# A change to a kernel

A Trainium2 kernel in raw Bass. Each change is traced through the code before it is run; then its result is given, and at the end why.

## The inputs

From the reference program:

~~~python
kernel_name = 'mk_macaron_d1_jaxref_r8_1e36f4'
~~~

The reference program's inputs, by name, type and shape:

~~~text
L0_attn_x: float32 [8, 512, 128]
L0_attn_Q: float32 [16, 64, 128]
L0_attn_K: float32 [16, 64, 128]
L0_attn_VO: float32 [16, 128, 128]
L0_ffn_qweights: int32 [6, 128, 128]
L0_ffn_scales: float32 [6, 128, 8]
L0_ffn_biases: float32 [6, 128]
L0_ffn_lora_a: float32 [6, 32, 128]
L0_ffn_lora_b: float32 [6, 128, 32]
L0_ffn_ln_gamma: float32 [3, 128]
L0_ffn_ln_beta: float32 [3, 128]
~~~

## The kernel

This version passes the check below. Parts that the changes do not touch are left out, as marked.

~~~python
import concourse.bass as bass
from concourse import mybir
from contextlib import ExitStack
F32 = mybir.dt.float32
F16 = mybir.dt.float16
I32 = mybir.dt.int32
ALU = mybir.AluOpType
ACT = mybir.ActivationFunctionType
AX = mybir.AxisListType
RMAX = bass.bass_isa.ReduceOp.max
def macaron(nc, x_d, q_d, k_d, vo_d, qw_d, sc_d, bias_d, la_d, lb_d, gam_d, bet_d, out_d):
    B, T, D = x_d.shape
    H = vo_d.shape[0]
    R = q_d.shape[1] // H
    NL = qw_d.shape[1]
    NB = NL // 2
    G = sc_d.shape[0]
    LR = la_d.shape[0]
    TT = T // 128
    NT = B * TT
    SG = B // 2
    GT = SG * TT
    NH = B * H
    RW = D + 1
    LN_EPS = 1e-5
    MAGIC = float(0x5F3759DF)
    EXPONENT = 0x7F800000
    ONE_BITS2 = float(254 << 23)
    QK_TOP = 2.0 ** -4
    VO_CLAMP = 2.0 ** 14
    ctx = ExitStack()
    with ctx:
        def sb(name, shape, dt=F32):
            return ctx.enter_context(nc.sbuf_tensor(name, shape, dt))
        def sem(name):
            return ctx.enter_context(nc.semaphore(name))
# ... lines 37 to 74 left out
        work_a = sb("work_a", [128, B, T])
        work_b = sb("work_b", [128, B, T])
        xhat = work_a[:, :, :].rearrange("p b (t d) -> p (b t) d", d=D)
        pair_ops = sb("pair_ops", [128, 4, T], F16)
        RING = 4
        head_ops = sb("head_ops", [128, RING, 4, T], F16)
        q1 = head_ops[:, :, 0, :]
        q2 = head_ops[:, :, 1, :]
        k1 = head_ops[:, :, 2, :]
        k2 = head_ops[:, :, 3, :]
        mcol = sb("mcol", [128, 2, TT, 128], F16)
        p32 = work_b[:, :, :].rearrange("p (a t) n -> p a t n", a=2)
        p_hi = sb("p_hi", [128, 2, TT, T], F16)
        p_lo = sb("p_lo", [128, 2, TT, T], F16)
        y_hi = sb("y_hi", [128, T], F16)
        y_lo = sb("y_lo", [128, T], F16)
        rinv = sb("rinv", [128, TT])
        ps = ctx.enter_context(nc.psum_tensor("ps", [128, 8, 512], F32))
        bank = [ps[:, b, :] for b in range(B)]
        s_ps = [ps[:, 2 * a:2 * a + 2, :] for a in range(2)]
        y_ps = ps[:, 4, :]
        qj_ps = ps[:, 5, :]
        kj_ps = ps[:, 7, :]
# ... lines 98 to 108 left out
        prep_p = sem("prep_p")
# ... lines 110 to 128 left out
        xth_ready = sem("xth_ready")
        xsplit_done = sem("xsplit_done")
        out_sem = sem("out_sem")
        q_proj = sem("q_proj")
        k_proj = sem("k_proj")
        qh_ready = sem("qh_ready")
        ql_ready = sem("ql_ready")
        kh_ready = sem("kh_ready")
        kl_ready = sem("kl_ready")
        q2_spread = sem("q2_spread")
        spread_done = [sem("spread_even"), sem("spread_odd")]
        max_mm = sem("max_mm")
        max_red = sem("max_red")
        m_turned = sem("m_turned")
        m_ready = sem("m_ready")
        exp_done = sem("exp_done")
# ... lines 145 to 158 left out
        class Link:
            def __init__(self):
                self.base, self.n = 0, 0
            def __call__(self, eng, ins, alone=False):
# ... lines 163 to 168 left out
                else:
                    eng.wait_ge(vch, self.base + self.n)
        @block.sync
        def _(sp):
            xv = x_d.rearrange("b (n p) d -> p (b n) d", p=128)
            def load_x(b):
                sp.dma_start(x[:, b * TT:(b + 1) * TT, :], xv[:, b * TT:(b + 1) * TT, :]).then_inc(x_in[b], 16)
            for b in range(SG):
                load_x(b)
            sp.dma_start(qw[:, :, :], qw_d).then_inc(w_in, 16)
            sp.dma_start(la[:, :, :], la_d).then_inc(w_in, 16)
            sp.dma_start(lb[:, :, :], lb_d).then_inc(w_in, 16)
            sp.dma_start(bias[:, :], bias_d).then_inc(w_in, 16)
            sp.dma_start(gam[:, :], gam_d).then_inc(w_in, 16)
            sp.dma_start(bet[:, :], bet_d).then_inc(w_in, 16)
            for b in range(SG, B):
                load_x(b)
            sp.dma_start(qk32[:, 0, :], q_d).then_inc(a_in, 16)
            sp.dma_start(qk32[:, 1, :], k_d).then_inc(a_in, 16)
            sp.dma_start(vo32[:, :, :], vo_d.rearrange("h d e -> d h e")).then_inc(a_in, 16)
            sp.dma_start(vo_last[:, :, :], vo_d[:, D - 1, :].partition_broadcast(128)).then_inc(a_in, 16)
            def spread(ready, ring):
                def q_halves(e):
                    half = slice(64 * e, 64 * e + 64)
                    sp.dma_start(head_ops[0:64, ring + e, 0, :], pair_ops[half, 0, :]).then_inc(spread_done[e], 16)
                    sp.dma_start(head_ops[64:128, ring + e, 0, :], pair_ops[half, 0, :]).then_inc(spread_done[e], 16)
                def k_halves(e):
                    half = slice(64 * e, 64 * e + 64)
                    sp.dma_start(head_ops[0:64, ring + e, 2:4, :],
                                 pair_ops[half, 2:3, :].to_broadcast([64, 2, T])).then_inc(spread_done[e], 16)
                def lows(e):
                    half = slice(64 * e, 64 * e + 64)
                    sp.dma_start(head_ops[64:128, ring + e, 2, :], pair_ops[half, 3, :]).then_inc(spread_done[e], 16)
                    sp.dma_start(head_ops[0:64, ring + e, 1, :], pair_ops[half, 1, :]).then_inc(q2_spread, 16)
                sp.wait_ge(qh_ready, ready)
                q_halves(0)
                sp.wait_ge(kh_ready, ready)
                k_halves(0)
                sp.wait_ge(ql_ready, ready)
                sp.wait_ge(kl_ready, ready)
                lows(0)
                q_halves(1)
                k_halves(1)
                lows(1)
            sp.wait_ge(prep_p, 8)
            spread(1, 0)
            spread(2, 2)
            with sp.Fori(0, NH // 4 - 1) as i:
                used = [sp.to_reg(8 * i + 4 * (j + 1)) for j in range(2)]
                ready = [sp.to_reg(2 * i + (j + 3)) for j in range(2)]
                for j in range(2):
                    sp.wait_ge(s_done, used[j])
                    spread(ready[j], 2 * j)
            ov = out_d.rearrange("b (n p) d -> p (b n) d", p=128)
            for b in range(B):
                sp.wait_ge(x1_ready, B + b + 1)
                sp.dma_start(ov[:, b * TT:(b + 1) * TT, :], x[:, b * TT:(b + 1) * TT, :]).then_inc(out_sem, 16)
            sp.wait_ge(out_sem, 16 * B)
        @block.gpsimd
        def _(pool):
            pool.memset(ident[:, :], 0.0).then_inc(prep_p, 1)
            pool.memset(mean_mat[:, :], 1.0 / D).then_inc(consts, 1)
            pool.memset(ones_col[:, :], 1.0 / D).then_inc(consts, 1)
            pool.wait_ge(prep_p, 1)
            pool.affine_select(out=ident[:, :], in_=ident[:, :], compare_op=ALU.not_equal, fill=1.0,
                               base=0, pattern=[[-1, 128]], channel_multiplier=1).then_inc(consts, 1)
            pool.wait_ge(a_in, 16 * 4)
            pool.tensor_tensor(vo32[:, :, :], vo32[:, :, :], vo_last[:, :, :], ALU.subtract).then_inc(prep_p, 1)
            pool.memset(xn_hi[:, :, D - 1:D], 1.0).then_inc(prep_p, 1)
            pool.memset(xn_lo[:, :, D - 1:D], 0.0).then_inc(prep_p, 1)
            pool.memset(mcol[:, :, :, :], 0.0).then_inc(prep_p, 1)
            pool.wait_ge(prep_p, 5)
            pool.memset(head_ops[64:128, :, 1, :], 0.0).then_inc(prep_p, 1)
            pool.wait_ge(prep_p, 6)
            pool.memset(head_ops[64:128, :, 3, :], 0.0).then_inc(prep_p, 1)
            pool.wait_ge(prep_p, 7)
            pool.memset(head_ops[64:65, :, 3, :], 1.0).then_inc(prep_p, 1)
            pool.wait_ge(prep_v, 2)
            pool.wait_ge(prep_p, 8)
            pool.partition_all_reduce(pow2[:, 0:3], amax[:, 0:3], 128, RMAX).then_inc(prep_p, 1)
            pool.wait_ge(prep_a, 3)
            pool.wait_ge(prep_p, 9)
            pool.tensor_tensor(w_lo[:, :, :], qk32[:, :, :], w_hi[:, :, :], ALU.subtract).then_inc(prep_p, 1)
            pool.wait_ge(prep_a, 5)
            pool.tensor_tensor(vo_lo[:, :, :], vo32[:, :, :], vo_hi[:, :, 0:D], ALU.subtract).then_inc(prep_p, 1)
            def xn_low(b):
                tiles = slice(b * TT, (b + 1) * TT)
                pool.wait_ge(xnh_ready, b + 1)
                pool.tensor_tensor(xn_lo[:, tiles, 0:D - 1], xhat[:, tiles, 0:D - 1], xn_hi[:, tiles, 0:D - 1],
                                   ALU.subtract).then_inc(xnl_ready, 1)
            for b in range(SG):
                xn_low(b)
            def p_low(k, par, a):
                pool.wait_ge(phi_done, 2 * k + (a + 1))
                rows = slice(2 * a, 2 * a + 2)
                pool.tensor_tensor(p_lo[:, par, rows, :], p32[:, par, rows, :], p_hi[:, par, rows, :],
                                   ALU.subtract).then_inc(plo_done, 1)
            def slot(k, j):
                for a in range(2):
                    if not isinstance(k, int) or k >= 2:
                        pool.wait_ge(av_half, 2 * (k - 2) + (a + 1))
                    p_low(k, j, a)
# ... lines 271 to 282 left out
        def _(act):
# ... lines 284 to 288 left out
            def pre(f, s):
                for c in range(SG):
                    b = s * SG + c
                    act.wait_ge(pre_t, f * B + b + 1)
                    nc.scalar.activation(hT[:, b, :], bank[b], ACT.Copy).then_inc(h_ready, 1)
            def norm_apply(u, s, batches=range(SG // 2, SG)):
                act.wait_ge(moments_ready, u + 1)
                for c in batches:
                    for t in range(c * TT, (c + 1) * TT):
                        ins = nc.scalar.activation(xhat[:, s * GT + t, :], x[:, s * GT + t, :], ACT.Identity,
                                                   scale=rstd[:, s, t:t + 1], bias=shift[:, s, t:t + 1])
                    ins.then_inc(xhat_a, 1)
            def at(f, n, s, c):
                return ((f * NB + n) * 2 + s) * SG + c + 1
# ... lines 303 to 330 left out
            def halves_tokens(u, b):
                wait_xhat(act, u, b % SG)
                tiles = slice(b * TT, (b + 1) * TT)
                nc.scalar.activation(xn_hi[:, tiles, 0:D - 1], xhat[:, tiles, 0:D - 1], ACT.Copy).then_inc(xnh_ready, 1)
            def halves_turned(b, src):
                act.wait_ge(xn_t, b + 1)
                nc.scalar.activation(xt_hi[:, b, :], src, ACT.Copy).then_inc(xth_ready, 1)
            def ffn(f):
                if f == 0:
                    norm_apply(0, 0)
                pre(f, 0)
                if f == 0:
                    act.wait_ge(prep_v, 1)
                for n in range(NB):
                    centre(f, n, 0)
                    if n:
                        gelu(f, n - 1, 1)
                    else:
                        norm_apply(4 * f + 1, 1)
                        pre(f, 1)
                    gelu(f, n, 0)
                    centre(f, n, 1)
                    if f == 0 and n == 1:
                        weight_halves()
                gelu(f, NB - 1, 1)
                if f == 0:
                    norm_apply(2, 0)
                    for b in range(SG):
                        halves_turned(b, bank[b])
                    for b in range(SG):
                        halves_tokens(2, b)
            ffn(0)
            def q_high(pair):
                act.wait_ge(q_proj, pair + 1)
                nc.scalar.activation(pair_ops[:, 0, :], qj_ps, ACT.Copy).then_inc(qh_ready, 1)
            def k_high(pair):
                act.wait_ge(k_proj, pair + 1)
                nc.scalar.activation(pair_ops[:, 2, :], kj_ps, ACT.Copy).then_inc(kh_ready, 1)
            def row_max(k, ring):
                act.wait_ge(m_turned, k + 1)
                nc.scalar.activation(q2[64:128, ring, :], qj_ps[64:128, :], ACT.Copy).then_inc(m_ready, 1)
            def exps(k, par, a):
                act.wait_ge(s_done, 2 * k + (a + 1))
                nc.scalar.activation(p32[:, par, 2 * a:2 * a + 2, :], s_ps[a], ACT.Exp,
                                     scale=exp_scale[:, 0:1]).then_inc(exp_done, 1)
            def p_high(k, par, a):
                act.wait_ge(exp_done, 2 * k + (a + 1))
                nc.scalar.activation(p_hi[:, par, 2 * a:2 * a + 2, :], p32[:, par, 2 * a:2 * a + 2, :],
                                     ACT.Copy).then_inc(phi_done, 1)
            def y_high(k):
                act.wait_ge(av_half, 2 * k + 2)
                nc.scalar.activation(y_hi[:, :], y_ps, ACT.Copy).then_inc(yh_ready, 1)
            def spread_over(pair):
                act.wait_ge(spread_done[0], 64 * pair)
                act.wait_ge(spread_done[1], 64 * pair)
                act.wait_ge(q2_spread, 32 * pair)
            def slot(k, j, lo, hi):
                if lo >= -1 and hi + 1 < NH:
                    for a in range(2):
                        if lo + 1 >= 2:
                            act.wait_ge(plo_done, 2 * (k - 1) + (a + 1))
                        exps(k + 1, (j + 1) % 2, a)
                    if lo + 1 >= 2:
                        act.wait_ge(av_half, 2 * (k - 1) + 1)
                    p_high(k + 1, (j + 1) % 2, 0)
                if lo >= -2 and hi + 2 < NH:
                    row_max(k + 2, (j + 2) % 4)
                if lo >= -1 and hi + 1 < NH:
                    if lo + 1 >= 2:
                        act.wait_ge(av_half, 2 * (k - 1) + 2)
                    p_high(k + 1, (j + 1) % 2, 1)
                if j % 2 == 0 and hi + 4 < NH:
                    pair = (k + 4) // 2 if isinstance(k, int) else pair_of(k, j)
                    if lo > -4:
                        spread_over(pair)
                    q_high(pair)
                    k_high(pair)
                if 0 <= lo < SG:
                    halves_turned(SG + k, late_ps)
                if lo >= 0:
                    if lo >= 1:
                        act.wait_ge(o_done, k)
                    y_high(k)
            quad = [None]
            def pair_of(k, j):
                return 2 * quad[0] + (j // 2 + 2)
            for k in range(-4, 4):
                slot(k, k % 4, k, k)
                if k == 0:
                    halves_tokens(3, SG)
# ... lines 421 to 424 left out
                if k == 2:
                    halves_tokens(3, SG + 2)
                    halves_tokens(3, SG + 3)
            with act.Fori(1, NH // 4 - 1) as i:
                quad[0] = i
                for j in range(4):
                    slot(4 * i + j, j, 4 + j, NH - 8 + j)
            for k in range(NH - 4, NH):
                slot(k, k % 4, k, k)
                if k == NH - 2:
                    norm_apply(4, 0)
            ffn(1)
        @block.vector
        def _(dve):
# ... lines 439 to 450 left out
            def weight_maxima():
                dve.wait_ge(a_in, 16 * 4)
                nc.vector.tensor_reduce(amax[:, 0:1], qk32[:, 0, :], AX.X, ALU.max, apply_absolute_value=True)
                nc.vector.tensor_reduce(amax[:, 1:2], qk32[:, 1, :], AX.X, ALU.max, apply_absolute_value=True)
                dve.wait_ge(prep_p, 2)
                link(dve, nc.vector.tensor_reduce(amax[:, 2:3], vo32[:, :, :].rearrange("p h d -> p (h d)"), AX.X,
                                                  ALU.max, apply_absolute_value=True))
                nc.vector.tensor_scalar(amax[:, 0:3], amax[:, 0:3], 1e-30, None, ALU.max).then_inc(prep_v, 1)
            def weight_scales():
                dve.wait_ge(prep_p, 9)
                link(dve, nc.vector.tensor_scalar(pow2[:, 0:3].bitcast(I32), pow2[:, 0:3].bitcast(I32), EXPONENT,
                                                  None, ALU.bitwise_and))
                link(dve, nc.vector.tensor_scalar(inv2[:, 0:3].bitcast(I32), pow2[:, 0:3].bitcast(I32), -1.0,
# ... lines 464 to 470 left out
            def norm_stats(batches, loaded=False):
                for b in batches:
                    if loaded:
                        dve.wait_ge(x_in[b], 16)
                    for t in range(b * TT, (b + 1) * TT):
                        ins = nc.vector.bn_stats(stats[:, t % GT, :], x[:, t, :])
                link(dve, ins)
# ... lines 478 to 485 left out
            def norm_apply(s, batches=range(SG // 2)):
                for c in batches:
                    for t in range(c * TT, (c + 1) * TT):
                        ins = nc.vector.tensor_scalar(xhat[:, s * GT + t, :], x[:, s * GT + t, :], mv[:, s, t, 0:1],
                                                      rstd[:, s, t:t + 1], ALU.subtract, ALU.mult)
                    ins.then_inc(xhat_v, 1)
# ... lines 492 to 537 left out
            def split(b, src):
                dve.wait_ge(xth_ready, b + 1)
                nc.vector.tensor_tensor(xt_lo[:, b, :], src, xt_hi[:, b, :], ALU.subtract).then_inc(xsplit_done, 1)
            def ffn(f):
                if f:
                    norm_stats([B - 1])
                else:
                    norm_stats(range(SG, B), loaded=True)
                norm_means(1)
                norm_sigmas(1)
                norm_apply(1)
                for n in range(NB):
                    if n:
                        step_z(f, n - 1, 1)
                    step_rsqrt(f, n, 0)
                    if n:
                        step_h(f, n - 1, 1)
                    step_z(f, n, 0)
                    if f == 0 and n == 0:
                        weight_maxima()
                    step_h(f, n, 0)
                    if f == 0 and n == 0:
                        weight_scales()
                    step_rsqrt(f, n, 1)
                step_x(f, 0)
                step_z(f, NB - 1, 1)
                if f == 0:
                    dve.wait_ge(x1_ready, SG)
                    norm_stats(range(SG))
                    norm_means(0)
                    norm_sigmas(0)
                    norm_apply(0)
                step_h(f, NB - 1, 1)
                step_x(f, 1)
                if f == 0:
                    for b in range(SG):
                        split(b, bank[b])
            ffn(0)
            ADD_LINKS = 1
            def q_low(pair):
                dve.wait_ge(qh_ready, pair + 1)
                nc.vector.tensor_tensor(pair_ops[:, 1, :], qj_ps, pair_ops[:, 0, :], ALU.subtract).then_inc(ql_ready, 1)
            def k_low(pair):
                dve.wait_ge(kh_ready, pair + 1)
                nc.vector.tensor_tensor(pair_ops[:, 3, :], kj_ps, pair_ops[:, 2, :], ALU.subtract).then_inc(kl_ready, 1)
            def reduce_max(k, par, a):
                dve.wait_ge(max_mm, 2 * k + (a + 1))
                nc.vector.tensor_reduce(mcol[:, par, 2 * a:2 * a + 2, R], s_ps[a], AX.X, ALU.max,
                                        negate=True).then_inc(max_red, 1)
            def y_low(k):
                dve.wait_ge(yh_ready, k + 1)
                nc.vector.tensor_tensor(y_lo[:, :], y_ps, y_hi[:, :], ALU.subtract).then_inc(yl_ready, 1)
            def add_out(mine, k, batch):
                dve.wait_ge(o_done, k + 1)
                mine(dve, nc.vector.reciprocal(rinv[:, :].rearrange("p (a b) -> p a b", a=2), o_ps[:, :, :, D]))
                for t in range(TT):
                    row = x[:, bass.ds(batch * TT + t, 1), :].rearrange("p a d -> p (a d)")
                    ins = nc.vector.scalar_tensor_tensor(row, o_ps[:, t // 2, t % 2, 0:D], rinv[:, t:t + 1], row,
                                                         ALU.mult, ALU.add)
                ins.then_inc(o_added, 1)
            def slot(mine, i, k, j, lo, hi):
                if lo >= 1 and lo - 1 < NH:
                    if lo >= 2:
                        dve.wait_ge(o_added, k - 1)
                    add_out(mine, k - 1, (i * 4 + (j - 1)) // H)
                if lo >= -3 and hi + 3 < NH:
                    maxima(k, j, lo, 0)
                    maxima(k, j, lo, 1)
                pair = 2 * i + (j // 2 + 2)
                if j % 2 == 0 and hi + 4 < NH:
                    if lo > -4:
                        dve.wait_ge(spread_done[0], 64 * pair)
                        dve.wait_ge(spread_done[1], 64 * pair)
                        dve.wait_ge(q2_spread, 32 * pair)
                    q_low(pair)
                    k_low(pair)
                if 0 <= lo < SG:
                    split(SG + k, late_ps)
                if 0 <= lo and hi < NH:
                    y_low(k)
            def maxima(k, j, lo, a):
                if lo + 3 >= 2 and a == 0:
                    dve.wait_ge(m_turned, k + 2)
                reduce_max(k + 3, (j + 3) % 2, a)
            for k in range(-4, 4):
                slot(link, k // 4, k, k % 4, k, k)
                if k == -4:
                    dve.wait_ge(x1_ready, B)
# ... lines 626 to 629 left out
                if k in (-1, 0):
                    norm_apply(1, [k + 1])
            start = link.base + link.n
            with dve.Fori(1, NH // 4 - 1) as i:
                mine = Link()
                mine.base = i * (4 * ADD_LINKS) + (start - 4 * ADD_LINKS)
                for j in range(4):
                    slot(mine, i, 4 * i + j, j, 4 + j, NH - 8 + j)
            link.base, link.n = start + (NH // 4 - 2) * 4 * ADD_LINKS, 0
            for k in range(NH - 4, NH + 1):
                slot(link, k // 4, k, k % 4, k, k)
                if k == NH - 4:
                    norm_stats(range(SG))
# ... lines 643 to 651 left out
        def _(pe):
# ... lines 653 to 658 left out
            ins.then_inc(prep_pe, 1)
            def turn(dst, src, done):
                for t in range(TT):
                    ins = nc.tensor.transpose(dst[:, t * 128:(t + 1) * 128], src(t), ident[:, :])
                ins.then_inc(done, 1)
            def at(f, n, s, c):
                return ((f * NB + n) * 2 + s) * SG + c + 1
            def batches(s):
                return [(c, s * SG + c) for c in range(SG)]
            def pre(f, s):
                for c, b in batches(s):
                    wait_xhat(pe, 4 * f + s, c)
                    turn(bank[b], lambda t: xhat[:, b * TT + t, :], pre_t)
# ... lines 672 to 697 left out
            def post(f, s):
                for c, b in batches(s):
                    pe.wait_ge(h_ready, f * (NB + 1) * B + B + ((NB - 1) * 2 + s) * SG + c + 1)
                    turn(bank[b], lambda t: hT[:, b, t * 128:(t + 1) * 128], post_t)
            def turn_xn(u, b, dst):
                wait_xhat(pe, u, b % SG)
                turn(dst, lambda t: xhat[:, b * TT + t, :], xn_t)
            def ffn(f):
                if f == 0:
                    pre(0, 0)
                    pe.wait_ge(prep_v, 1)
                for n in range(NB):
                    lin1(f, n, 0)
                    if n:
                        spread_rstd(f, n - 1, 1)
                    variance(f, n, 0)
                    if n:
                        lin2(f, n - 1, 1)
                    else:
                        pre(f, 1)
                    spread_rstd(f, n, 0)
                    lin1(f, n, 1)
                    lin2(f, n, 0)
                    variance(f, n, 1)
                post(f, 0)
                spread_rstd(f, NB - 1, 1)
                lin2(f, NB - 1, 1)
                if f == 0:
                    for b in range(SG):
                        turn_xn(2, b, bank[b])
                post(f, 1)
            ffn(0)
            pe.wait_ge(prep_a, 5)
            pe.wait_ge(prep_p, 11)
            pe.wait_ge(xsplit_done, 1)
            def project(dst, which, pair, col, batch, done):
                hi = w_hi[:, which, bass.ds(col, 128)]
                lo = w_lo[:, which, bass.ds(col, 128)]
                xh = xt_hi[:, bass.ds(batch, 1), :].rearrange("p a t -> p (a t)")
                xl = xt_lo[:, bass.ds(batch, 1), :].rearrange("p a t -> p (a t)")
                nc.tensor.matmul(dst, hi, xh, start=True, stop=False)
                nc.tensor.matmul(dst, hi, xl, start=False, stop=False)
                nc.tensor.matmul(dst, lo, xh, start=False, stop=True).then_inc(done, 1)
            def maxima(k, ring, a):
                for t in (2 * a, 2 * a + 1):
                    ins = nc.tensor.matmul(s_ps[a][:, t % 2, :], q1[:, ring, t * 128:(t + 1) * 128], k1[:, ring, :],
                                           start=True, stop=True)
                ins.then_inc(max_mm, 1)
            def turn_max(k, par):
                for t in range(TT):
                    ins = nc.tensor.matmul(qj_ps[:, t * 128:(t + 1) * 128], mcol[:, par, t, :], ident16[:, :],
                                           start=True, stop=True)
                ins.then_inc(m_turned, 1)
            def scores(k, ring, a):
                for u in (2 * a, 2 * a + 1):
                    keys = slice(u * 128, (u + 1) * 128)
                    nc.tensor.matmul(s_ps[a][:, u % 2, :], k1[:, ring, keys], q1[:, ring, :], start=True, stop=False)
                    ins = nc.tensor.matmul(s_ps[a][:, u % 2, :], k2[:, ring, keys], q2[:, ring, :],
                                           start=False, stop=True)
                ins.then_inc(s_done, 1)
            def weigh(par, a, batch):
                for u in (2 * a, 2 * a + 1):
                    row = bass.ds(batch * TT + u, 1)
                    xh = xn_hi[:, row, :].rearrange("p a d -> p (a d)")
                    xl = xn_lo[:, row, :].rearrange("p a d -> p (a d)")
                    nc.tensor.matmul(y_ps, xh, p_hi[:, par, u, :], start=(u == 0), stop=False)
                    nc.tensor.matmul(y_ps, xl, p_hi[:, par, u, :], start=False, stop=False)
                    ins = nc.tensor.matmul(y_ps, xh, p_lo[:, par, u, :], start=False, stop=(u == TT - 1))
                ins.then_inc(av_half, 1)
# ... lines 767 to 775 left out
                ins.then_inc(o_done, 1)
            QPB = H // 4
            def slot(i, k, j, lo, hi):
                pair = 2 * i + (j // 2 + 2)
                pj_head = ((i + 1) % QPB) * 4 + j
                if lo >= -1 and hi + 1 < NH:
                    pe.wait_ge(m_ready, k + 2)
                    pe.wait_ge(q2_spread, 32 * (2 * i + ((j + 1) // 2 + 1)))
                    if hi + 2 < NH:
                        pe.wait_ge(max_red, 2 * k + 5)
                    else:
                        pe.wait_ge(exp_done, 2 * k + 1)
                    scores(k + 1, (j + 1) % 4, 0)
                    if hi + 2 < NH:
                        pe.wait_ge(max_red, 2 * k + 6)
                    else:
                        pe.wait_ge(exp_done, 2 * k + 2)
                    scores(k + 1, (j + 1) % 4, 1)
                if lo >= -2 and hi + 2 < NH:
                    pe.wait_ge(max_red, 2 * k + 6)
                    pe.wait_ge(ql_ready, pairs_so_far(i, j, k))
                    turn_max(k + 2, j % 2)
                if lo >= 1:
                    pe.wait_ge(yl_ready, k)
                    if lo >= 2:
                        pe.wait_ge(o_added, k - 1)
                    pe.wait_ge(kl_ready, pairs_so_far(i, j, k))
                    if hi < SG:
                        pe.wait_ge(xsplit_done, SG + k)
                    outputs((4 * i + (j - 1)) % H)
                if 0 <= lo < NH:
                    pe.wait_ge(plo_done, 2 * k + 1)
                    weigh(j % 2, 0, i // QPB)
                all_maxima(i, k, j, lo, hi)
                if j % 2 == 0 and hi + 4 < NH:
                    if lo >= -2:
                        pe.wait_ge(m_ready, k + 3)
                    project(qj_ps, 0, pair, pj_head * R, (i + 1) // QPB, q_proj)
                    if lo >= 1:
                        pe.wait_ge(o_added, k)
                    project(kj_ps, 1, pair, pj_head * R, (i + 1) // QPB, k_proj)
                if 0 <= lo < SG:
                    if lo >= 1:
                        pe.wait_ge(o_added, k)
                    turn_xn(3, SG + k, late_ps)
                if 0 <= lo < NH:
                    pe.wait_ge(plo_done, 2 * k + 2)
                    weigh(j % 2, 1, i // QPB)
            def all_maxima(i, k, j, lo, hi):
                if lo >= -3 and hi + 3 < NH:
                    pe.wait_ge(spread_done[(j + 3) % 2], 64 * spread_pairs(i, j))
                    if lo >= -1:
                        pe.wait_ge(exp_done, 2 * k + 3)
                    if lo + 2 >= 0:
                        pe.wait_ge(max_red, 2 * k + 5)
                    maxima(k + 3, (j + 3) % 4, 0)
                    if lo >= -1:
                        pe.wait_ge(exp_done, 2 * k + 4)
                    if lo + 2 >= 0:
                        pe.wait_ge(max_red, 2 * k + 6)
                    maxima(k + 3, (j + 3) % 4, 1)
            def pairs_so_far(i, j, k):
                n = 2 * i + ((j + 3) // 2 + 1)
                return n if not isinstance(n, int) else min(n, NH // 2)
            def spread_pairs(i, j):
                return 2 * i + ((j + 3) // 2 + 1)
            for k in range(-4, 4):
                slot(k // 4, k, k % 4, k, k)
                if k == -4:
                    pe.wait_ge(xsplit_done, SG)
                if k == -1:
                    pe.wait_ge(xnl_ready, SG)
            pe.wait_ge(xnl_ready, B)
            pe.wait_ge(xsplit_done, B)
            with pe.Fori(1, NH // 4 - 1) as i:
                for j in range(4):
                    slot(i, 4 * i + j, j, 4 + j, NH - 8 + j)
            for k in range(NH - 4, NH + 1):
                slot(k // 4, k, k % 4, k, k)
                if k == NH - 1:
                    pre(1, 0)
            ffn(1)
def kernel(**inputs):
# ... lines 859 to 862 left out
    D = a["L0_attn_x"].shape[2]
# ... lines 864 to 878 left out
    args = [nc.dram_tensor(n + "_dram", v.shape, mybir.dt.from_np(v.dtype), kind="ExternalInput").ap()
            for n, v in arrays.items()]
    out = nc.dram_tensor("out", a["L0_attn_x"].shape, F32, kind="ExternalOutput").ap()
# ... lines 882 to 885 left out
~~~

## The check

Each version is built for the chip and then run in the instruction-level simulator with its race detector on. The run must end, and the outputs must be finite and agree with the reference within bounds. A version can fail by a data race, a semaphore race, a deadlock, NaN or inf, wrong values, a read of memory that it has not written, or a refusal by the build. The simulator fills memory that was never written with NaN and refuses most reads of bytes that still belong to an earlier tile.

## Change 1, to the kernel above

~~~diff
--- before.py
+++ after.py
@@ -75,7 +75,7 @@
         work_a = sb("work_a", [128, B, T])
         work_b = sb("work_b", [128, B, T])
         xhat = work_a[:, :, :].rearrange("p b (t d) -> p (b t) d", d=D)
-        pair_ops = sb("pair_ops", [128, 4, T], F16)
+        pair_ops = sb("pair_ops", [128, 2, 4, T], F16)
         RING = 4
         head_ops = sb("head_ops", [128, RING, 4, T], F16)
         q1 = head_ops[:, :, 0, :]
@@ -83,6 +83,7 @@
         k1 = head_ops[:, :, 2, :]
         k2 = head_ops[:, :, 3, :]
         mcol = sb("mcol", [128, 2, TT, 128], F16)
+        M_ROWS = slice(R, R + 64, 32)
         p32 = work_b[:, :, :].rearrange("p (a t) n -> p a t n", a=2)
         p_hi = sb("p_hi", [128, 2, TT, T], F16)
         p_lo = sb("p_lo", [128, 2, TT, T], F16)
@@ -187,19 +188,19 @@
             sp.dma_start(qk32[:, 1, :], k_d).then_inc(a_in, 16)
             sp.dma_start(vo32[:, :, :], vo_d.rearrange("h d e -> d h e")).then_inc(a_in, 16)
             sp.dma_start(vo_last[:, :, :], vo_d[:, D - 1, :].partition_broadcast(128)).then_inc(a_in, 16)
-            def spread(ready, ring):
+            def spread(ready, ring, buf):
                 def q_halves(e):
                     half = slice(64 * e, 64 * e + 64)
-                    sp.dma_start(head_ops[0:64, ring + e, 0, :], pair_ops[half, 0, :]).then_inc(spread_done[e], 16)
-                    sp.dma_start(head_ops[64:128, ring + e, 0, :], pair_ops[half, 0, :]).then_inc(spread_done[e], 16)
+                    sp.dma_start(head_ops[0:64, ring + e, 0, :], pair_ops[half, buf, 0, :]).then_inc(spread_done[e], 16)
+                    sp.dma_start(head_ops[64:128, ring + e, 0, :], pair_ops[half, buf, 0, :]).then_inc(spread_done[e], 16)
                 def k_halves(e):
                     half = slice(64 * e, 64 * e + 64)
                     sp.dma_start(head_ops[0:64, ring + e, 2:4, :],
-                                 pair_ops[half, 2:3, :].to_broadcast([64, 2, T])).then_inc(spread_done[e], 16)
+                                 pair_ops[half, buf, 2:3, :].to_broadcast([64, 2, T])).then_inc(spread_done[e], 16)
                 def lows(e):
                     half = slice(64 * e, 64 * e + 64)
-                    sp.dma_start(head_ops[64:128, ring + e, 2, :], pair_ops[half, 3, :]).then_inc(spread_done[e], 16)
-                    sp.dma_start(head_ops[0:64, ring + e, 1, :], pair_ops[half, 1, :]).then_inc(q2_spread, 16)
+                    sp.dma_start(head_ops[64:128, ring + e, 2, :], pair_ops[half, buf, 3, :]).then_inc(spread_done[e], 16)
+                    sp.dma_start(head_ops[0:64, ring + e, 1, :], pair_ops[half, buf, 1, :]).then_inc(q2_spread, 16)
                 sp.wait_ge(qh_ready, ready)
                 q_halves(0)
                 sp.wait_ge(kh_ready, ready)
@@ -210,15 +211,15 @@
                 q_halves(1)
                 k_halves(1)
                 lows(1)
-            sp.wait_ge(prep_p, 8)
-            spread(1, 0)
-            spread(2, 2)
+            sp.wait_ge(prep_p, 9)
+            spread(1, 0, 0)
+            spread(2, 2, 1)
             with sp.Fori(0, NH // 4 - 1) as i:
                 used = [sp.to_reg(8 * i + 4 * (j + 1)) for j in range(2)]
                 ready = [sp.to_reg(2 * i + (j + 3)) for j in range(2)]
                 for j in range(2):
                     sp.wait_ge(s_done, used[j])
-                    spread(ready[j], 2 * j)
+                    spread(ready[j], 2 * j, j)
             ov = out_d.rearrange("b (n p) d -> p (b n) d", p=128)
             for b in range(B):
                 sp.wait_ge(x1_ready, B + b + 1)
@@ -242,12 +243,13 @@
             pool.wait_ge(prep_p, 6)
             pool.memset(head_ops[64:128, :, 3, :], 0.0).then_inc(prep_p, 1)
             pool.wait_ge(prep_p, 7)
-            pool.memset(head_ops[64:65, :, 3, :], 1.0).then_inc(prep_p, 1)
+            pool.memset(head_ops[64:65, 0:RING:2, 3, :], 1.0).then_inc(prep_p, 1)
+            pool.memset(head_ops[96:97, 1:RING:2, 3, :], 1.0).then_inc(prep_p, 1)
             pool.wait_ge(prep_v, 2)
-            pool.wait_ge(prep_p, 8)
+            pool.wait_ge(prep_p, 9)
             pool.partition_all_reduce(pow2[:, 0:3], amax[:, 0:3], 128, RMAX).then_inc(prep_p, 1)
             pool.wait_ge(prep_a, 3)
-            pool.wait_ge(prep_p, 9)
+            pool.wait_ge(prep_p, 10)
             pool.tensor_tensor(w_lo[:, :, :], qk32[:, :, :], w_hi[:, :, :], ALU.subtract).then_inc(prep_p, 1)
             pool.wait_ge(prep_a, 5)
             pool.tensor_tensor(vo_lo[:, :, :], vo32[:, :, :], vo_hi[:, :, 0:D], ALU.subtract).then_inc(prep_p, 1)
@@ -360,15 +362,16 @@
                     for b in range(SG):
                         halves_tokens(2, b)
             ffn(0)
-            def q_high(pair):
+            def q_high(pair, buf):
                 act.wait_ge(q_proj, pair + 1)
-                nc.scalar.activation(pair_ops[:, 0, :], qj_ps, ACT.Copy).then_inc(qh_ready, 1)
-            def k_high(pair):
+                nc.scalar.activation(pair_ops[:, buf, 0, :], qj_ps, ACT.Copy).then_inc(qh_ready, 1)
+            def k_high(pair, buf):
                 act.wait_ge(k_proj, pair + 1)
-                nc.scalar.activation(pair_ops[:, 2, :], kj_ps, ACT.Copy).then_inc(kh_ready, 1)
-            def row_max(k, ring):
-                act.wait_ge(m_turned, k + 1)
-                nc.scalar.activation(q2[64:128, ring, :], qj_ps[64:128, :], ACT.Copy).then_inc(m_ready, 1)
+                nc.scalar.activation(pair_ops[:, buf, 2, :], kj_ps, ACT.Copy).then_inc(kh_ready, 1)
+            def row_max(pair, ring):
+                act.wait_ge(m_turned, pair + 1)
+                rows = qj_ps[64:128, :].rearrange("p (a t) -> p a t", a=1).to_broadcast([64, 2, T])
+                nc.scalar.activation(q2[64:128, ring:ring + 2, :], rows, ACT.Copy).then_inc(m_ready, 1)
             def exps(k, par, a):
                 act.wait_ge(s_done, 2 * k + (a + 1))
                 nc.scalar.activation(p32[:, par, 2 * a:2 * a + 2, :], s_ps[a], ACT.Exp,
@@ -380,10 +383,11 @@
             def y_high(k):
                 act.wait_ge(av_half, 2 * k + 2)
                 nc.scalar.activation(y_hi[:, :], y_ps, ACT.Copy).then_inc(yh_ready, 1)
-            def spread_over(pair):
-                act.wait_ge(spread_done[0], 64 * pair)
-                act.wait_ge(spread_done[1], 64 * pair)
-                act.wait_ge(q2_spread, 32 * pair)
+            def pair_free(pair):
+                act.wait_ge(spread_done[0], 64 * (pair - 1))
+                act.wait_ge(spread_done[1], 64 * (pair - 1))
+                act.wait_ge(q2_spread, 32 * (pair - 1))
+                act.wait_ge(max_mm, 4 * (pair - 1))
             def slot(k, j, lo, hi):
                 if lo >= -1 and hi + 1 < NH:
                     for a in range(2):
@@ -393,18 +397,18 @@
                     if lo + 1 >= 2:
                         act.wait_ge(av_half, 2 * (k - 1) + 1)
                     p_high(k + 1, (j + 1) % 2, 0)
-                if lo >= -2 and hi + 2 < NH:
-                    row_max(k + 2, (j + 2) % 4)
+                if j % 2 == 0 and lo >= -2 and hi + 2 < NH:
+                    row_max(2 * (k // 4 if quad[0] is None else quad[0]) + (j // 2 + 1), (j + 2) % 4)
                 if lo >= -1 and hi + 1 < NH:
                     if lo + 1 >= 2:
                         act.wait_ge(av_half, 2 * (k - 1) + 2)
                     p_high(k + 1, (j + 1) % 2, 1)
-                if j % 2 == 0 and hi + 4 < NH:
-                    pair = (k + 4) // 2 if isinstance(k, int) else pair_of(k, j)
-                    if lo > -4:
-                        spread_over(pair)
-                    q_high(pair)
-                    k_high(pair)
+                if j % 2 == 1 and hi + 5 < NH:
+                    pair = 2 * (k // 4 if quad[0] is None else quad[0]) + ((j + 5) // 2)
+                    if lo + 5 >= 4:
+                        pair_free(pair)
+                    q_high(pair, ((j + 5) // 2) % 2)
+                    k_high(pair, ((j + 5) // 2) % 2)
                 if 0 <= lo < SG:
                     halves_turned(SG + k, late_ps)
                 if lo >= 0:
@@ -412,9 +416,7 @@
                         act.wait_ge(o_done, k)
                     y_high(k)
             quad = [None]
-            def pair_of(k, j):
-                return 2 * quad[0] + (j // 2 + 2)
-            for k in range(-4, 4):
+            for k in range(-5, 4):
                 slot(k, k % 4, k, k)
                 if k == 0:
                     halves_tokens(3, SG)
@@ -425,11 +427,12 @@
                 if k == 2:
                     halves_tokens(3, SG + 2)
                     halves_tokens(3, SG + 3)
-            with act.Fori(1, NH // 4 - 1) as i:
+            with act.Fori(1, NH // 4 - 2) as i:
                 quad[0] = i
                 for j in range(4):
-                    slot(4 * i + j, j, 4 + j, NH - 8 + j)
-            for k in range(NH - 4, NH):
+                    slot(4 * i + j, j, 4 + j, NH - 12 + j)
+            quad[0] = None
+            for k in range(NH - 8, NH):
                 slot(k, k % 4, k, k)
                 if k == NH - 2:
                     norm_apply(4, 0)
@@ -457,7 +460,7 @@
                                                   ALU.max, apply_absolute_value=True))
                 nc.vector.tensor_scalar(amax[:, 0:3], amax[:, 0:3], 1e-30, None, ALU.max).then_inc(prep_v, 1)
             def weight_scales():
-                dve.wait_ge(prep_p, 9)
+                dve.wait_ge(prep_p, 10)
                 link(dve, nc.vector.tensor_scalar(pow2[:, 0:3].bitcast(I32), pow2[:, 0:3].bitcast(I32), EXPONENT,
                                                   None, ALU.bitwise_and))
                 link(dve, nc.vector.tensor_scalar(inv2[:, 0:3].bitcast(I32), pow2[:, 0:3].bitcast(I32), -1.0,
@@ -574,15 +577,17 @@
                         split(b, bank[b])
             ffn(0)
             ADD_LINKS = 1
-            def q_low(pair):
+            def q_low(pair, buf):
                 dve.wait_ge(qh_ready, pair + 1)
-                nc.vector.tensor_tensor(pair_ops[:, 1, :], qj_ps, pair_ops[:, 0, :], ALU.subtract).then_inc(ql_ready, 1)
-            def k_low(pair):
+                nc.vector.tensor_tensor(pair_ops[:, buf, 1, :], qj_ps, pair_ops[:, buf, 0, :],
+                                        ALU.subtract).then_inc(ql_ready, 1)
+            def k_low(pair, buf):
                 dve.wait_ge(kh_ready, pair + 1)
-                nc.vector.tensor_tensor(pair_ops[:, 3, :], kj_ps, pair_ops[:, 2, :], ALU.subtract).then_inc(kl_ready, 1)
-            def reduce_max(k, par, a):
-                dve.wait_ge(max_mm, 2 * k + (a + 1))
-                nc.vector.tensor_reduce(mcol[:, par, 2 * a:2 * a + 2, R], s_ps[a], AX.X, ALU.max,
+                nc.vector.tensor_tensor(pair_ops[:, buf, 3, :], kj_ps, pair_ops[:, buf, 2, :],
+                                        ALU.subtract).then_inc(kl_ready, 1)
+            def reduce_max(unit, par, t):
+                dve.wait_ge(max_mm, unit + 1)
+                nc.vector.tensor_reduce(mcol[:, par, t, M_ROWS], s_ps[t % 2], AX.X, ALU.max,
                                         negate=True).then_inc(max_red, 1)
             def y_low(k):
                 dve.wait_ge(yh_ready, k + 1)
@@ -600,26 +605,25 @@
                     if lo >= 2:
                         dve.wait_ge(o_added, k - 1)
                     add_out(mine, k - 1, (i * 4 + (j - 1)) // H)
-                if lo >= -3 and hi + 3 < NH:
-                    maxima(k, j, lo, 0)
-                    maxima(k, j, lo, 1)
-                pair = 2 * i + (j // 2 + 2)
-                if j % 2 == 0 and hi + 4 < NH:
-                    if lo > -4:
-                        dve.wait_ge(spread_done[0], 64 * pair)
-                        dve.wait_ge(spread_done[1], 64 * pair)
-                        dve.wait_ge(q2_spread, 32 * pair)
-                    q_low(pair)
-                    k_low(pair)
+                if lo >= -4 and hi + 4 < NH:
+                    if j % 2 == 0 and lo >= 0:
+                        dve.wait_ge(m_turned, 2 * i + (j // 2 + 1))
+                    for a in range(2):
+                        reduce_max(2 * k + (8 + a), (j // 2) % 2, 2 * (j % 2) + a)
+                pair = 2 * i + (j + 5) // 2
+                buf = ((j + 5) // 2) % 2
+                if j % 2 == 1 and hi + 5 < NH:
+                    if lo + 5 >= 4:
+                        dve.wait_ge(spread_done[0], 64 * (pair - 1))
+                        dve.wait_ge(spread_done[1], 64 * (pair - 1))
+                        dve.wait_ge(q2_spread, 32 * (pair - 1))
+                    q_low(pair, buf)
+                    k_low(pair, buf)
                 if 0 <= lo < SG:
                     split(SG + k, late_ps)
                 if 0 <= lo and hi < NH:
                     y_low(k)
-            def maxima(k, j, lo, a):
-                if lo + 3 >= 2 and a == 0:
-                    dve.wait_ge(m_turned, k + 2)
-                reduce_max(k + 3, (j + 3) % 2, a)
-            for k in range(-4, 4):
+            for k in range(-5, 4):
                 slot(link, k // 4, k, k % 4, k, k)
                 if k == -4:
                     dve.wait_ge(x1_ready, B)
@@ -630,13 +634,13 @@
                 if k in (-1, 0):
                     norm_apply(1, [k + 1])
             start = link.base + link.n
-            with dve.Fori(1, NH // 4 - 1) as i:
+            with dve.Fori(1, NH // 4 - 2) as i:
                 mine = Link()
                 mine.base = i * (4 * ADD_LINKS) + (start - 4 * ADD_LINKS)
                 for j in range(4):
-                    slot(mine, i, 4 * i + j, j, 4 + j, NH - 8 + j)
-            link.base, link.n = start + (NH // 4 - 2) * 4 * ADD_LINKS, 0
-            for k in range(NH - 4, NH + 1):
+                    slot(mine, i, 4 * i + j, j, 4 + j, NH - 12 + j)
+            link.base, link.n = start + (NH // 4 - 3) * 4 * ADD_LINKS, 0
+            for k in range(NH - 8, NH + 1):
                 slot(link, k // 4, k, k % 4, k, k)
                 if k == NH - 4:
                     norm_stats(range(SG))
@@ -728,9 +732,9 @@
                 post(f, 1)
             ffn(0)
             pe.wait_ge(prep_a, 5)
-            pe.wait_ge(prep_p, 11)
+            pe.wait_ge(prep_p, 12)
             pe.wait_ge(xsplit_done, 1)
-            def project(dst, which, pair, col, batch, done):
+            def project(dst, which, col, batch, done):
                 hi = w_hi[:, which, bass.ds(col, 128)]
                 lo = w_lo[:, which, bass.ds(col, 128)]
                 xh = xt_hi[:, bass.ds(batch, 1), :].rearrange("p a t -> p (a t)")
@@ -738,10 +742,11 @@
                 nc.tensor.matmul(dst, hi, xh, start=True, stop=False)
                 nc.tensor.matmul(dst, hi, xl, start=False, stop=False)
                 nc.tensor.matmul(dst, lo, xh, start=False, stop=True).then_inc(done, 1)
-            def maxima(k, ring, a):
-                for t in (2 * a, 2 * a + 1):
-                    ins = nc.tensor.matmul(s_ps[a][:, t % 2, :], q1[:, ring, t * 128:(t + 1) * 128], k1[:, ring, :],
-                                           start=True, stop=True)
+            def maxima(buf, t):
+                for e in range(2):
+                    half = slice(64 * e, 64 * e + 64)
+                    ins = nc.tensor.matmul(s_ps[t % 2][:, e, :], pair_ops[half, buf, 0, t * 128:(t + 1) * 128],
+                                           pair_ops[half, buf, 2, :], start=True, stop=True)
                 ins.then_inc(max_mm, 1)
             def turn_max(k, par):
                 for t in range(TT):
@@ -776,44 +781,55 @@
                 ins.then_inc(o_done, 1)
             QPB = H // 4
             def slot(i, k, j, lo, hi):
-                pair = 2 * i + (j // 2 + 2)
-                pj_head = ((i + 1) % QPB) * 4 + j
+                ahead = 2 * i + (j + 5) // 2
                 if lo >= -1 and hi + 1 < NH:
-                    pe.wait_ge(m_ready, k + 2)
-                    pe.wait_ge(q2_spread, 32 * (2 * i + ((j + 1) // 2 + 1)))
-                    if hi + 2 < NH:
-                        pe.wait_ge(max_red, 2 * k + 5)
-                    else:
-                        pe.wait_ge(exp_done, 2 * k + 1)
-                    scores(k + 1, (j + 1) % 4, 0)
-                    if hi + 2 < NH:
-                        pe.wait_ge(max_red, 2 * k + 6)
-                    else:
-                        pe.wait_ge(exp_done, 2 * k + 2)
-                    scores(k + 1, (j + 1) % 4, 1)
-                if lo >= -2 and hi + 2 < NH:
-                    pe.wait_ge(max_red, 2 * k + 6)
-                    pe.wait_ge(ql_ready, pairs_so_far(i, j, k))
-                    turn_max(k + 2, j % 2)
+                    mine = 2 * i + (j + 1) // 2
+                    pe.wait_ge(m_ready, mine + 1)
+                    pe.wait_ge(spread_done[(j + 1) % 2], 64 * (mine + 1))
+                    pe.wait_ge(q2_spread, 32 * (mine + 1))
+                    for a in range(2):
+                        if hi + 3 < NH:
+                            pe.wait_ge(max_red, 2 * k + (7 + a))
+                        else:
+                            pe.wait_ge(exp_done, 2 * k + (1 + a))
+                        scores(k + 1, (j + 1) % 4, a)
+                if j % 2 == 0 and lo >= -2 and hi + 2 < NH:
+                    pe.wait_ge(max_red, 2 * k + 8)
+                    pe.wait_ge(ql_ready, projected(i, j))
+                    turn_max(k + 2, (j // 2 + 1) % 2)
                 if lo >= 1:
                     pe.wait_ge(yl_ready, k)
                     if lo >= 2:
                         pe.wait_ge(o_added, k - 1)
-                    pe.wait_ge(kl_ready, pairs_so_far(i, j, k))
+                    pe.wait_ge(kl_ready, projected(i, j))
                     if hi < SG:
                         pe.wait_ge(xsplit_done, SG + k)
                     outputs((4 * i + (j - 1)) % H)
                 if 0 <= lo < NH:
                     pe.wait_ge(plo_done, 2 * k + 1)
                     weigh(j % 2, 0, i // QPB)
-                all_maxima(i, k, j, lo, hi)
-                if j % 2 == 0 and hi + 4 < NH:
-                    if lo >= -2:
-                        pe.wait_ge(m_ready, k + 3)
-                    project(qj_ps, 0, pair, pj_head * R, (i + 1) // QPB, q_proj)
+                if lo >= -4 and hi + 4 < NH:
+                    if j % 2 == 0:
+                        pe.wait_ge(qh_ready, 2 * i + (j // 2 + 3))
+                        pe.wait_ge(kh_ready, 2 * i + (j // 2 + 3))
+                    for a in range(2):
+                        if lo >= -1:
+                            pe.wait_ge(exp_done, 2 * k + (3 + a))
+                        if lo >= -3:
+                            pe.wait_ge(max_red, 2 * k + (7 + a))
+                        maxima((j // 2) % 2, 2 * (j % 2) + a)
+                if j % 2 == 1 and hi + 5 < NH:
+                    if lo >= -1:
+                        pe.wait_ge(m_ready, ahead - 1)
+                    if lo >= -3:
+                        pe.wait_ge(ql_ready, ahead)
+                        pe.wait_ge(kl_ready, ahead)
+                    quads = i + (j + 5) // 4
+                    pj_head = (quads % QPB) * 4 + (j + 5) % 4
+                    project(qj_ps, 0, pj_head * R, quads // QPB, q_proj)
                     if lo >= 1:
                         pe.wait_ge(o_added, k)
-                    project(kj_ps, 1, pair, pj_head * R, (i + 1) // QPB, k_proj)
+                    project(kj_ps, 1, pj_head * R, quads // QPB, k_proj)
                 if 0 <= lo < SG:
                     if lo >= 1:
                         pe.wait_ge(o_added, k)
@@ -821,25 +837,10 @@
                 if 0 <= lo < NH:
                     pe.wait_ge(plo_done, 2 * k + 2)
                     weigh(j % 2, 1, i // QPB)
-            def all_maxima(i, k, j, lo, hi):
-                if lo >= -3 and hi + 3 < NH:
-                    pe.wait_ge(spread_done[(j + 3) % 2], 64 * spread_pairs(i, j))
-                    if lo >= -1:
-                        pe.wait_ge(exp_done, 2 * k + 3)
-                    if lo + 2 >= 0:
-                        pe.wait_ge(max_red, 2 * k + 5)
-                    maxima(k + 3, (j + 3) % 4, 0)
-                    if lo >= -1:
-                        pe.wait_ge(exp_done, 2 * k + 4)
-                    if lo + 2 >= 0:
-                        pe.wait_ge(max_red, 2 * k + 6)
-                    maxima(k + 3, (j + 3) % 4, 1)
-            def pairs_so_far(i, j, k):
-                n = 2 * i + ((j + 3) // 2 + 1)
+            def projected(i, j):
+                n = 2 * i + ((j - 1) // 2 + 3)
                 return n if not isinstance(n, int) else min(n, NH // 2)
-            def spread_pairs(i, j):
-                return 2 * i + ((j + 3) // 2 + 1)
-            for k in range(-4, 4):
+            for k in range(-5, 4):
                 slot(k // 4, k, k % 4, k, k)
                 if k == -4:
                     pe.wait_ge(xsplit_done, SG)
@@ -847,10 +848,10 @@
                     pe.wait_ge(xnl_ready, SG)
             pe.wait_ge(xnl_ready, B)
             pe.wait_ge(xsplit_done, B)
-            with pe.Fori(1, NH // 4 - 1) as i:
+            with pe.Fori(1, NH // 4 - 2) as i:
                 for j in range(4):
-                    slot(i, 4 * i + j, j, 4 + j, NH - 8 + j)
-            for k in range(NH - 4, NH + 1):
+                    slot(i, 4 * i + j, j, 4 + j, NH - 12 + j)
+            for k in range(NH - 8, NH + 1):
                 slot(k // 4, k, k % 4, k, k)
                 if k == NH - 1:
                     pre(1, 0)
~~~

### Trace

1. The diff in order.
 - `pair_ops` becomes `[128, 2, 4, T]` F16, two buffers. `M_ROWS = slice(R, R + 64, 32)` is new.
 - SP: `spread` takes `buf`; the start wait becomes `prep_p` 9.
 - Pool: the ones row becomes two memsets (partition 64 for even ring slots, 96 for odd); later `prep_p` counts rise by one.
 - ACT: `q_high`/`k_high` take `buf`; `row_max` runs per pair; `spread_over` becomes `pair_free`; slots run from -5, the loop is one trip shorter and the tail starts at NH-8.
 - DVE: `q_low`/`k_low` take `buf`; `reduce_max` runs per unit, one query tile for two heads; same new ranges.
 - PE: `maxima` reads `pair_ops` directly at K=64 and writes `s_ps` (banks 0-3); waits and placement in `slot` are rewritten; `all_maxima`, `pairs_so_far` and `spread_pairs` are removed, `projected` added.

2. Space and shapes. `pair_ops` grows by 4·T·2 bytes per partition. `T` is 512, from one bank holding `y_hi`'s source, so this is 4 KiB; the SBUF total cannot be formed because the other tensors are left out. R is 64, since `project` takes 128 columns for two heads. `M_ROWS` picks columns 64 and 96. `mcol[:, par, t, M_ROWS]` is [128, 2], and the reduction of `s_ps[t % 2]` ([128, 2, 512]) over X also gives [128, 2]. The shapes match.

3. Row of ones. `pool.memset(head_ops[96:97, 1:RING:2, 3, :], 1.0)` serves odd heads, column 96 turned to partition 96. Even heads use 64. `row_max` copies both turned rows into both heads' `q2[64:128]`, and `k2` is zero on the row that is not its own, because the previous memset over 64:128 was waited for at 7. The two ones memsets touch disjoint partitions and ring slots. Increments: eight before, nine now, so `prep_p` 9, 10 and 12 agree with the later waits.

4. First projections. k=-5: i=-2, j=3, `ahead` = -4+4 = 0, `quads` = -2+2 = 0, `pj_head` = 0. k=-3: i=-1, j=1, `ahead` = 1, `pj_head` = 2, with `ql_ready` and `kl_ready` ≥ 1. Numbering is right. Writing banks 5 and 7 at k=-5 comes directly after `pe.wait_ge(xsplit_done, 1)`, as the old slot -4 projection did. The first split follows `step_x(0, 1)` in DVE program order, though that function is partly left out.

5. First maxima. They are now in slot k=-4 (`lo >= -4`), where the old code had `lo >= -3`. With i=-1, j=0 the waits are `qh_ready` ≥ -2+3 = 1 and `kh_ready` ≥ 1. The `exp_done` wait needs lo ≥ -1 and the `max_red` wait lo ≥ -3, so neither applies. The writes are t=0 to banks 0 and 1, then t=1 to banks 2 and 3.

6. Who else uses banks 0-3 then? `turn_xn(2, b, bank[b])` puts the turned tokens there for b in range(SG). ACT reads them in `halves_turned(b, bank[b])`, and DVE reads them in `split(b, bank[b])`, which increments `xsplit_done`. The driver calls `slot(k // 4, k, k % 4, k, k)` first and only afterwards runs `if k == -4: pe.wait_ge(xsplit_done, SG)`. In the old code that wait stood between slot -4 and the first maxima at slot -3. Now the maxima precede it. Does another wait cover the splits?

7. Chain test. `xsplit_done` ≥ 1 before the loop covers split(0) only. `qh_ready` and `kh_ready` come from ACT's `q_high(0, ...)` and `k_high(0, ...)` in slot -5. ACT runs in order after its four `halves_turned`, so ACT's reads are covered. Those two calls wait on `q_proj` and `k_proj`, which PE increments; `pair_free` needs lo ≥ -1. No ACT wait here depends on split(1) or later. `prep_a` 5 and `prep_p` 12 come from ACT and Pool; the printed Pool chain depends on `prep_v`, long before the splits. DVE's `ql_ready` comes after the splits, but PE first waits for it in slot -3.

8. So split(1), `nc.vector.tensor_tensor(xt_lo[:, 1, :], src, ...)` reading `ps[:, 1, :]`, and maxima t=0, e=1, writing `s_ps[0][:, 1, :]`, which is that same bank 1, have no order between them. The same holds for bank[2] and bank[3] against t=1 where SG is 4, which `SG + 3` suggests. The Trainium skill's page "PSUM — Partial Sum Buffer" says engines do not order themselves and that a TensorE write beside a VectorE read in one bank and quadrant is a collision. The timings are also close: three remaining splits of roughly 0.66 µs each against six matmuls and the ACT copies. The data race stands.

9. PE tiling in `maxima`. e=0 reads partitions 0-63 and e=1 reads 64-127, which are different row tiles, but they write different banks (`[:, e, :]`). The last matmul carries the increment, and matmuls complete in program order by the TensorE page of the Trainium skill. This closes.

10. Unit counts. k=-4 waits for units 0,1 and k=-3 for 2,3, with par 0; k=-2 gives units 4,5, par 1. `turn_max` at k=-2 waits `max_red` ≥ 4 and uses par (1+1)%2 = 0, pair 0. At k=0, `turn_max` waits 8 with par 1 and DVE waits `m_turned` ≥ 1 before rewriting par 0. A middle trip k=4 (i=1) waits `max_red` 16, the units of pairs 0 to 3, and turns pair 3. At the tail, k=NH-4 stops maxima (`hi + 4 < NH`) and turns the last pair at `max_red` 2·NH; `scores` at NH-3 onward falls back on `exp_done`. No circular wait appears.

11. Spread semaphores. Per pair each `spread_done[e]` receives four DMAs, 64. Before, `spread_over(pair)` waited for everything issued before a new pair was written, so a threshold was an exact total. Now pair 1's `q_high` at slot -3 waits for no DMA, and SP runs `spread(2, 2, 1)` with no completion wait after `spread(1, 0, 0)`. PE in slot -1 waits `spread_done[0]` ≥ 64 with mine=0, while pair 1's DMAs on that same semaphore may be in flight.

12. The "DMA: Bandwidth & Descriptors" page says completion is not FIFO per issuing engine, and that two DMAs sharing one semaphore can fill a threshold early. So 64 can be met by part of pair 0 plus part of pair 1. `pair_free(2)`, in ACT's slot -1, has the same weakness. That is a semaphore race, but it begins only after pair 1 is projected in slot -3.

13. Operands elsewhere: `rows` is a PSUM read with a repeated middle dimension, written to SBUF by ACT, with no partition step beyond dim 0. `q2[64:128, ring:ring + 2, :]` reuse follows the `s_done` waits of the preceding `exps`. These close.

14. Weighing. Nothing printed suggests a build refusal. Two faults remain: the unordered PSUM access in slot -4 (split(1) to split(3) against the maxima) and the shared spread semaphore from about slot -3 to -1. The first is met earlier in the run and holds by absence of ordering on every schedule. Forecast: a data race on PSUM banks 1 to 3, with the semaphore race behind it.

Verdict before the run: it fails with a data race (chance of passing: 5 in 100).

### Result

The version failed with a data race.

~~~text
PsumBankConflict: PSUM bank conflict (core 0): PE WRITE(ps) and the earlier DVE READ(ps) both use PSUM bank 1, partitions 0-31, and nothing orders them: the earlier instruction is DVE instruction #300 and engine PE is only synchronized with DVE instructions through #299.
Prior Instruction I-1560 : DVE TensorTensor wait:S[xth_ready]>=2 out=[dt.float16@xt_lo_set+512:[[4096, 128], [1, 512]]] in=[dt.float32@ps_set+512:[[4096, 128], [1, 512]], dt.float16@xt_hi_set+512:[[4096, 128], [1, 512]]] op=AluOpType.subtract  update:S[xsplit_done]++1
Current Instruction I-2967 :  PE Matmult out=[dt.float32@ps_set+512:[[4096, 128], [1, 512]]] in=[dt.float16@pair_ops_set+263168:[[4096, 64], [1, 512]], dt.float16@pair_ops_set+262144:[[4096, 64], [1, 128]]] start_tensor_calc=True stop_tensor_calc=True tile_size=(64, 128) tile_position=(64, 0)  update:S[max_mm]++1
~~~

## Trying a fix

Steps 6 to 8 found it: I-1560 is `split(1)`, DVE #300; PE's I-2967, `maxima` with e=1, writes bank 1 knowing DVE only through #299. Steps 11 and 12 name the spread fault. Also mended: at even j `projected` counts one pair short, so `turn_max` can overtake `q_low`.

~~~diff
--- before.py
+++ after.py
@@ -213,5 +213,10 @@
                 lows(1)
             sp.wait_ge(prep_p, 9)
+            def spread_over(pairs):
+                sp.wait_ge(spread_done[0], 64 * pairs)
+                sp.wait_ge(spread_done[1], 64 * pairs)
+                sp.wait_ge(q2_spread, 32 * pairs)
             spread(1, 0, 0)
+            spread_over(1)
             spread(2, 2, 1)
             with sp.Fori(0, NH // 4 - 1) as i:
@@ -220,4 +225,5 @@
                 for j in range(2):
                     sp.wait_ge(s_done, used[j])
+                    spread_over(2 * i + (j + 2))
                     spread(ready[j], 2 * j, j)
             ov = out_d.rearrange("b (n p) d -> p (b n) d", p=128)
@@ -839,9 +845,9 @@
                     weigh(j % 2, 1, i // QPB)
             def projected(i, j):
-                n = 2 * i + ((j - 1) // 2 + 3)
+                n = 2 * i + (j // 2 + 3)
                 return n if not isinstance(n, int) else min(n, NH // 2)
             for k in range(-5, 4):
                 slot(k // 4, k, k % 4, k, k)
-                if k == -4:
+                if k == -5:
                     pe.wait_ge(xsplit_done, SG)
                 if k == -1:
~~~

Waiting after slot -5 orders every early split before the first `maxima`. SP drains each pair's DMAs before issuing the next, so increments a wait did not count follow those it counted. With `j // 2 + 3`, slot -2 waits for two `q_low` results before `turn_max`. The new waits depend only on earlier work, so no cycle is seen. Left-out code and SP's threshold expressions remain the risk. Chance of passing: 77 in 100.

The patched version passed the check.

The run confirms the patch as a whole; no hunk was tested alone, and it was not run on a chip. It cures the fault: all SG splits end before slot -4's `maxima`. `spread_over` on SP gives up having two pairs' spreads in flight, an overlap that a semaphore set for each `pair_ops` buffer would keep. The two buffers, the paired maxima and the earlier projections remain.

## Why change 1 failed

The deciding rule, from the message and the PSUM page, is that a TensorE write and a VectorE read of one bank and quadrant need an order. Before the change, the full `xsplit_done` wait gave it, because the first `maxima` ran in slot -3. On a chip such an overlap raises `PSUM_COLLISION` with wrong data, and an early write destroys the source that `split` needs.

The trace in hindsight. Steps 6 to 8 decided it, and the message names step 8's pair. Step 14's "Two faults remain" is false: there are three. At k=-2 `projected` gives 1 although pair 1 is already in `qj_ps`, so `turn_max` can overwrite bank 5 before `q_high` and `q_low` read it (not run alone). The trace never recounted that helper; `j // 2 + 3` in the patched version gives 2 there.

The semaphore race of steps 11 and 12 is sound but was not run alone: pair 1's increments are ordered neither after the wait for 64 nor after pair 0's increments. In the patched version they follow pair 0's. Step 14's range for this race, slots -3 to -1, is too short: in SP's loop the `s_done` wait covers only pairs up to two before the one being spread, so the DMAs of the pair just before it may still be in flight there too. Step 4 leaned on the left-out `step_x`.

To carry over. When a software-pipelined stage moves to an earlier slot, check that each one-time wait between start-up slots that guards a bank or buffer still precedes the stage's first access to it, or that another wait covers that access. Recount each helper whose result is a wait's threshold.
